# A change to a kernel

A Trainium2 kernel in raw Bass. Each change is traced through the code before it is run; then its result is given, and at the end why.

## The inputs

The reference program's inputs, by name, type and shape:

~~~text
x: float32 [1, 64, 128]
ctx_1024: float32 [1, 6272, 128]
L0_xattn_in_proj_weight: float32 [384, 128]
L0_xattn_in_proj_bias: float32 [384]
L0_xattn_out_proj_weight: float32 [128, 128]
L0_xattn_out_proj_bias: float32 [128]
L0_xattn_lambda_q1: float32 [4]
L0_xattn_lambda_k1: float32 [4]
L0_xattn_lambda_q2: float32 [4]
L0_xattn_lambda_k2: float32 [4]
L0_attn_w_q: float32 [128, 128]
L0_attn_w_k: float32 [128, 128]
L0_attn_w_v: float32 [128, 128]
L0_attn_w_o: float32 [128, 128]
L0_attn_rel_bias_table: float32 [32, 16]
L0_ffn_rw1: float32 [128, 512]
L0_ffn_rb1: float32 [512]
L0_ffn_rw2: float32 [512, 8]
L0_ffn_rb2: float32 [8]
L0_ffn_ew1: float32 [8, 128, 512]
L0_ffn_eb1: float32 [8, 512]
L0_ffn_ew2: float32 [8, 512, 128]
L0_ffn_eb2: float32 [8, 128]
~~~

## The kernel

This version passes the check below. Parts that the changes do not touch are left out, as marked.

~~~python
from contextlib import ExitStack
import numpy as np
import concourse.bass as bass
from concourse import mybir
F32 = mybir.dt.float32
F16 = mybir.dt.float16
U32 = mybir.dt.uint32
ALU = mybir.AluOpType
ACT = mybir.ActivationFunctionType
AX = mybir.AxisListType
P = 128
T = 64
S = 6272
D = 128
H = 16
HD = D // H
SUB = HD // 2
GROUPS = H // 2
GD = 2 * HD
BLK = 32
STK = 4 * GD
VW = HD + 1
KT = S // P
CHUNKS = 7
CK = S // CHUNKS
U = 2 * CHUNKS
UK = S // U
SCALE_IN = 16.0
MSCALE = SCALE_IN * SCALE_IN
MPAIR = float(np.array([MSCALE, MSCALE], np.float16).view(np.float32)[0])
EPS = 1e-5
LAMBDA_INIT = 0.8 - 0.6
E = 8
FH = 512
FC = FH // P
WSCALE = 16.0
N1 = FH + E * FH
N2 = E * FC * D
STAGE = 1024
N_BIAS = 6 * P
HALFROWS = 64
KROWS = 4 * HD
ROW0 = 32
MAX_ROW = (0, 96)
PAIRS = 13
NT = 4
COLS = 2 * T
RING = 3
PROBS = 8
KBUF = 3
CAUGHT_UP = 2
BIAS_AT = 4
SUMS_AT_ROW = (1, 2, 3, 4, 5, 6)
SUMS_AT = (11,)
UNITS_AT = ((1, 1, 1, 1, 1, 1, 2, 1, 1, 2, 1, 1), (1,) * 12, (0,) * 12)
VALUES_AT = ((0, 0, 0, 0, 2, 2, 1, 1, 1, 1, 1, 0), (2, 0, 1, 1, 1, 1, 1, 1, 1, 1, 1, 0), (2, 0, 1, 1, 1, 1, 1, 1, 1, 1, 1, 0))
SPLIT1 = 4 * CK
PER_SLOT = 2 * PAIRS + 1
LAST_E = PER_SLOT * GROUPS - 1
RING_BANK = []
# ... lines 61 to 63 left out
ORDER = [(x.rstrip("0123456789"), int(x.lstrip("kvmqx") or 0)) for x in (
    "k0 k1 x k2 q0 k3 q1 k4 k5 k6 m0 k7 m1 k8 v0 m2 k9 m3 k10 v1 m4 k11 m5 k12 v2 m6 k13 m7 v3 "
    "m8 v4 m9 v5 m10 v6 m11 v7 m12 v8 m13 v9 m14 m15").split()]
UNITS = [x for x in ORDER if x[0] in "kv"]
FIRST_PASS1 = sum(1 for x in ORDER[:ORDER.index(("m", 1))] if x[0] in "kv")
UNIT_BANK = []
# ... lines 70 to 72 left out
WARM = 8
V_BLOCKS = 10
LATE_V = [(40, 4), (44, 4), (48, 1)]
IDLE = (7, 4, 6, 4, 7, 18, 2, 3)
A_COLS = dict(x=D, ident=P, bk=1, bq=GROUPS, maskq=4, wk=D, wv=D, wq=GROUPS * STK)
A_FIRST = A_COLS["x"] + A_COLS["ident"] + 1 + GROUPS + 4
B_COLS = dict(sel=2 * VW, vb=1, bo=D, lamq=2 * SUB, lamk=2 * SUB, wo=D, awq=D, awk=D, awv=D, awo=2 * D,
              maskk=H // 2, maskh=2, tri=E * E, flip=P, rw2=FC * E, ident2=T)
D_COLS = dict(table=H, onehot=2 * T - 1, spread=E * T, biases=N_BIAS, ones=P, rb2=E)
def offsets(cols):
    out, at = {}, 0
    for k, n in cols.items():
        out[k] = (at, at + n)
        at += n
    return out, at
A_AT, A_N = offsets(A_COLS)
B_AT, B_N = offsets(B_COLS)
D_AT, D_N = offsets(D_COLS)
def perceiver_layer(nc, a_in, ctx_in, b_in, w1_in, w2_in, d_in, bias_scratch, kparts_dram, out):
    with ExitStack() as ctx:
        def sb(name, shape, dt=F32):
            return ctx.enter_context(nc.sbuf_tensor(name, shape, dt))
        def sem(name):
            return ctx.enter_context(nc.semaphore(name))
# ... lines 97 to 100 left out
        bparts = sb("bparts", [P, N_BIAS], F16)
        spread16 = sb("spread16", [P, E * T], F16)
# ... lines 103 to 120 left out
        w2p = ctxT[:, 0:N2].bitcast(F16).rearrange("p (a n) -> p a n", a=2)
# ... lines 122 to 151 left out
        kbd = sb("kbd", [P, H // 2, T])
# ... lines 153 to 156 left out
        ssub = sb("ssub", [P, H // 2, T])
# ... lines 158 to 166 left out
        lg = sb("lg", [T, E])
        gt = sb("gt", [T, E, E])
        eq = sb("eq", [T, E, E])
        eqt = sb("eqt", [T, E, E])
        ahead = sb("ahead", [T, E, E])
        rank = sb("rank", [T, E])
        lmx = sb("lmx", [T, 1])
        lsub = sb("lsub", [T, E])
        lexp = sb("lexp", [T, E])
        sel2 = sb("sel2", [T, E])
        den = sb("den", [T, 1])
        rden = sb("rden", [T, 1])
        gdiag = sb("gdiag", [T, E, T])
        gall = ssub
        unscale = sb("unscale", [T, P])
        hs = kst[:, 0, 0:4 * 2 * 8 * T].rearrange("p (b m n) -> p b m n", b=4, m=2)
        gated = kbd
        ysum = sb("ysum", [P, 2, T])
        y = sb("y", [T, D])
        def a_(k):
            return wa[:, A_AT[k][0]:A_AT[k][1]]
        def b_(k, n=P):
            return wb[0:n, B_AT[k][0]:B_AT[k][1]]
        def d_(k, n):
            return wd[0:n, D_AT[k][0]:D_AT[k][1]]
        ident = a_("ident")
        p1 = ctx.enter_context(nc.psum_tensor("p1", [P, 2, 2, 512], F32))
        ring = ctx.enter_context(nc.psum_tensor("ring", [P, RING, 512], F32))
        acc = ctx.enter_context(nc.psum_tensor("acc", [P, 512], F32))
        sums_ps = acc[:, 0:2 * COLS].rearrange("p (s n) -> p s n", s=2)
        a_in_s = sem("a_loaded")
        b_in_s = sem("b_loaded")
        d_in_s = sem("d_loaded")
        w_in = [sem(f"weights_staged{n}") for n in range(2)]
        w_scaled = sem("weights_scaled")
        w_high = sem("weights_high_part")
        w_split = sem("weights_split")
        unscale_set = sem("unscale_set")
        table_in = sem("spare_set")
        warm_set = sem("warm_set")
        kst_set = [sem(f"keys_constant_rows{n}") for n in range(KBUF)]
        ctx_in_s = [sem(f"ctx_loaded{c}") for c in range(CHUNKS)]
        kst0_in = [sem(f"keys0_stacked{c}") for c in range(CHUNKS)]
        kst1_in = [sem(f"keys1_stacked{n}") for n in range(2)]
        kst_in = [sem(f"keys_stacked{n}") for n in range(KBUF)]
        k_out = [sem(f"keys_spread{n}") for n in range(2)]
        wv_in = sem("wv_loaded")
        wq_in = sem("wq_loaded")
        pick_done = sem("permutation_done")
        wqp_done = sem("wq_permuted")
# ... lines 217 to 281 left out
        attn2_done = sem("self_attn_done")
        proj2_ps = sem("self_attention_in_psum")
        x2_done = sem("x2_done")
        hr_ps = sem("router_hidden_in_psum")
        hr_done = sem("router_hidden_done")
        lg_ps = sem("router_logits_in_psum")
        gate_s = sem("gate_steps")
        lexp_done = sem("router_exp_done")
        he_ps = sem("expert_hidden_in_psum")
        hs_done = sem("expert_hidden_done")
        eo_ps = sem("expert_out_in_psum")
        hl_done = sem("expert_hidden_low_done")
        gdiag_done = sem("gates_spread")
        gall_ps = sem("gates_in_psum")
        gall_done = sem("gates_on_all_partitions")
        gated_done = sem("gated_done")
        ysum_done = sem("mixture_summed")
        y_ps = sem("mixture_in_psum")
        y_done = sem("y_done")
        out_done = sem("out_written")
        rel_ps = sem("rel_in_psum")
        rel_sb = sem("rel_in_sbuf")
        rel_out = sem("rel_in_dram")
        rel_in = sem("rel_spread")
        block = ctx.enter_context(nc.Block())
        def entry(g, p, s):
            return PER_SLOT * g + 1 + 2 * p + s + (p == PAIRS - 1 and g < GROUPS - 1)
        def row_entry(g):
            return PER_SLOT * g - 2 if g else 0
        def stacked(g):
            return 32 * (g // KBUF + (g % KBUF == 2))
        def tiles_of(p):
            return range(NT * p, min(NT * p + NT, KT))
        def bank(i):
            return p1[:, i // 2, i % 2, :] if i < 4 else ring[:, i - 4, :] if i < 7 else acc[:, :]
        def rows(s):
            return slice(ROW0 + KROWS * s, ROW0 + KROWS * s + KROWS)
        def tile(s):
            return slice(HALFROWS * s, HALFROWS * s + HALFROWS)
        def by_rows(ap):
            return ap.rearrange("p (c s d a) -> p s d c a", c=2, s=2, a=2)
        po = bank(7)[:, 2 * COLS:2 * COLS + H * VW].rearrange("p (h v) -> p h v", h=H)
        x1_ps = bank(0)[0:T, 0:D]
        x2_ps = bank(4)[0:T, 2 * D:3 * D]
        y_bank = bank(5)[0:T, D:2 * D]
        sc = bank(6).rearrange("p (h k) -> p h k", h=H // 2)
        def q_psum(g0, g1):
            return bank(7 if g0 else 0)[:, T * g0:T * g1].rearrange("p (g t) -> p g t", g=g1 - g0)
        SPLITS = [(p, n, min(n + STAGE, total)) for p, total in enumerate((N1, N2)) for n in range(0, total, STAGE)]
        ALL_READ = LAST_E + 1
        def unit_read(engine, i):
            kind, u = UNITS[i]
            if kind == "v":
                engine.wait_ge(v_read, u + 1)
            elif u % 2 == 0:
                engine.wait_ge(klo_even, u // 2 + 1)
            else:
                engine.wait_ge(k_read, u + 1)
        def bank_read(engine, b, n=len(UNITS)):
            used = [i for i in range(n) if UNIT_BANK[i] == b]
            if used:
                unit_read(engine, used[-1])
        def sums(pe, g):
            pe.wait_ge(acc_saved, g + 1)
            for h in range(2):
                i = 2 * g + h
                last = pe.matmul(po[:, i, :], accs[:, g, COLS * h:COLS * h + COLS],
                                 b_("sel")[:, VW * h:VW * h + VW], start=False, stop=True, skip_group_check=True)
            return last
        def mixture_bias(pe, out, k, n0, n, start=True):
            pe.matmul(out[:, n0:n0 + n], bparts[:, P * k:P * k + P], spread16[:, n0:n0 + n], start=start, stop=False,
                      skip_group_check=True)
        def keep_clock(pe, n):
            for _ in range(n):
                pe.matmul(bank(3)[:, 0:P], warm[:, 0:P], warm[:, 0:P], start=True, stop=True)
        def add_to_bank(pe, out, x):
            pe.matmul(out, ident[0:T, 0:T], x, start=True, stop=False, skip_group_check=True)
        def split_products(pe, out, w, x):
            for wn in range(2):
                for xn_ in range(2):
                    last = pe.matmul(out, w(wn), x(xn_), start=False, stop=True, skip_group_check=True)
            return last
        def tail_pe(pe):
            sums(pe, GROUPS - 1).then_inc(po_ps, 1)
            pe.wait_ge(xbo_done, 1)
# ... lines 367 to 372 left out
            pe.wait_ge(attnT_done, 1)
            pe.matmul(x1_ps, attnT[:, :], b_("wo"), start=False, stop=True, skip_group_check=True).then_inc(proj1_ps, 1)
            pe.wait_ge(ring_read, ALL_READ)
            pe.wait_ge(rel_in, 32)
# ... lines 377 to 379 left out
            pe.wait_ge(xn_done, 2)
            pe.transpose(bank(5)[:, 0:T], xn[:, :], ident[0:T, 0:T]).then_inc(xnT_ps, 1)
            keep_clock(pe, IDLE[3])
            pe.wait_ge(xnT_done, 2)
            pe.matmul(bank(4)[:, 0:T], b_("awq"), x1T[:, 0, :], start=True, stop=True)
            pe.matmul(bank(2)[:, 0:T], b_("awk"), x1T[:, 0, :], start=True, stop=True).then_inc(qk_ps, 1)
            pe.wait_ge(x1_done, 1)
            pe.matmul(bank(7)[:, 0:D], x1T[:, :, :].rearrange("p a t -> p (a t)"), b_("awv"),
# ... lines 388 to 391 left out
            pe.matmul(bank(6), qTs[:, :, :].rearrange("p a t -> p (a t)"), kbd[:, :, :].rearrange("p h k -> p (h k)"),
                      start=False, stop=True, skip_group_check=True).then_inc(sc_ps, 1)
            add_to_bank(pe, x2_ps, x1[:, :])
            keep_clock(pe, IDLE[5])
# ... lines 396 to 414 left out
            pe.transpose(bank(2)[:, 0:2 * T], rspread[:, :, :, :].rearrange("p m h v -> p (m h v)"),
                         ident).then_inc(recT_ps, 1)
            keep_clock(pe, IDLE[7])
            pe.wait_ge(attn2_done, 1)
            for half in range(2):
                last = pe.matmul(x2_ps, attn2[:, half, :], b_("awo")[:, D * half:D * half + D], start=False,
                                 stop=(half == 1), skip_group_check=True)
            last.then_inc(proj2_ps, 1)
            pe.wait_ge(biases_split, 1)
            mixture_bias(pe, bank(6), 4, 0, FC * T)
            for b in range(4):
                mixture_bias(pe, bank(b), b, 0, 8 * T)
            mixture_bias(pe, bank(7), 5, 0, E // 2 * T)
            mixture_bias(pe, bank(6), 5, E // 2 * T, E // 2 * T, start=False)
            pe.wait_ge(xn_done, 3)
            pe.transpose(bank(4)[:, 0:T], xn[:, :], ident[0:T, 0:T]).then_inc(xnT_ps, 1)
            pe.wait_ge(x2_done, 1)
            add_to_bank(pe, y_bank, x2[:, :])
            pe.wait_ge(w_split, len(SPLITS))
            pe.wait_ge(xnT_done, 4)
            for f in range(FC):
                last = split_products(pe, bank(6)[:, T * f:T * f + T],
                                      lambda n: w1p[:, n, P * f:P * f + P], lambda n: x2T[:, n, :])
            last.then_inc(hr_ps, 1)
            def expert_hidden(b):
                for n in range(8):
                    k = FH + (8 * b + n) * P
                    last = split_products(pe, bank(b)[:, T * n:T * n + T],
                                          lambda m: w1p[:, m, k:k + P], lambda m: x2T[:, m, :])
                last.then_inc(he_ps, 1)
            def expert_out(b):
                pe.wait_ge(hl_done, b + 1)
                for n in range(8):
                    e, f = 2 * b + n // FC, n % FC
                    k = (e * FC + f) * D
                    last = split_products(pe, bank(7 if e < E // 2 else 6)[:, T * e:T * e + T],
                                          lambda m: w2p[:, m, k:k + D], lambda m: hs[:, b, m, T * n:T * n + T])
                return last
            expert_hidden(0)
            pe.wait_ge(hr_done, 1)
            pe.matmul(bank(5)[0:T, 0:E], d_("ones", 1)[:, 0:T], d_("rb2", 1), start=False, stop=False,
                      skip_group_check=True)
            for f in range(FC):
                last = pe.matmul(bank(5)[0:T, 0:E], hr[:, f, :], b_("rw2")[:, E * f:E * f + E],
                                 start=False, stop=(f == FC - 1), skip_group_check=True)
            last.then_inc(lg_ps, 1)
            for b in range(1, 4):
                expert_hidden(b)
            expert_out(0)
            expert_out(1).then_inc(eo_ps, 1)
            pe.wait_ge(gdiag_done, 1)
            pe.wait_ge(unscale_set, 1)
            pe.matmul(bank(4), unscale[:, :], gdiag[:, :, :].rearrange("p e t -> p (e t)"), start=True,
                      stop=True).then_inc(gall_ps, 1)
            expert_out(2)
            expert_out(3).then_inc(eo_ps, 1)
            for half in range(2):
                pe.wait_ge(ysum_done, half + 1)
                last = pe.matmul(y_bank, ysum[:, half, :], ident, start=False, stop=(half == 1), skip_group_check=True)
            last.then_inc(y_ps, 1)
        def tail_act(act):
            act.wait_ge(ln_s, 4 + 1)
            nc.scalar.copy(x1[:, :], x1_ps).then_inc(x1_done, 1)
            act.wait_ge(qk_ps, 1)
            for half in range(2):
                nc.scalar.activation(qTs[:, half, :], bank(4)[:, 0:T], ACT.Copy,
                                     scale=b_("maskh")[:, half:half + 1]).then_inc(qT_done, 1)
            act.wait_ge(vbd_zero, 1)
            act.wait_ge(v_ps, 1)
            for h2 in range(2):
                r = T * h2
                nc.scalar.copy(vbd[r:r + T, :, HD * h2:HD * h2 + HD],
                               bank(7)[r:r + T, 0:D].rearrange("p (n h v) -> p n h v", h=2, v=HD)[:, :, h2, :]
                               ).then_inc(vbd_done, 1)
            for n in range(2):
                act.wait_ge(ssub_done, n + 1)
                nc.scalar.activation(sexp[:, 4 * n:4 * n + 4, :], ssub[:, 4 * n:4 * n + 4, :],
                                     ACT.Exp).then_inc(sexp_done, 1)
            act.wait_ge(pT_ps, 2)
            nc.scalar.copy(pT[:, 2:4, :, :].rearrange("p a b t -> p (a b t)"),
                           bank(7)[:, 0:2 * P]).then_inc(pT1_done, 1)
            act.wait_ge(recT_ps, 1)
            nc.scalar.copy(recT[:, :, :].rearrange("p a t -> p (a t)"), bank(2)[:, 0:2 * T]).then_inc(recT_done, 1)
            act.wait_ge(ln_s, 8 + 1)
            nc.scalar.copy(x2[:, :], x2_ps).then_inc(x2_done, 1)
            act.wait_ge(hr_ps, 1)
            nc.scalar.activation(hr[:, :, :].rearrange("p f t -> p (f t)"), bank(6)[:, 0:FC * T], ACT.Relu,
                                 scale=1.0 / WSCALE).then_inc(hr_done, 1)
            for b in range(4):
                act.wait_ge(he_ps, b + 1)
                nc.scalar.activation(hs[:, b, 0, :], bank(b), ACT.Relu).then_inc(hs_done, 1)
                if b == 1:
                    act.wait_ge(gate_s, 3)
                    nc.scalar.activation(lexp[:, :], lsub[:, :], ACT.Exp).then_inc(lexp_done, 1)
            act.wait_ge(gall_ps, 1)
            nc.scalar.copy(gall[:, :, :].rearrange("p e t -> p (e t)"), bank(4)).then_inc(gall_done, 1)
        def deviation(pool, n):
            pool.wait_ge(ln_s, 4 * n + 3)
            nc.gpsimd.tensor_tensor(rstd[:, :], veps[:, :], power[:, :], ALU.pow).then_inc(ln_s, 1)
        def layer_norm(dve, x_ps, x, x_done, n):
            nc.vector.bn_stats(stats[:, :], x_ps).then_inc(ln_s, 1)
            dve.wait_ge(ln_s, 4 * n + 1)
            nc.vector.bn_aggr(mv[:, :], stats[:, :]).then_inc(ln_s, 1)
            dve.wait_ge(ln_s, 4 * n + 2)
            nc.vector.tensor_scalar(veps[:, :], mv[:, 1:2], EPS, None, ALU.add).then_inc(ln_s, 1)
            dve.wait_ge(x_done, 1)
            dve.wait_ge(ln_s, 4 * n + 4)
            nc.vector.tensor_scalar(xn[:, :], x, mv[:, 0:1], rstd[:, 0:1],
                                    ALU.subtract, ALU.mult).then_inc(xn_done, 1)
        def tail_dve(dve):
            dve.wait_ge(po_ps, 1)
# ... lines 526 to 528 left out
            nc.vector.scalar_tensor_tensor(out=o2[:, :, :], in0=po[:, :, 0:HD], scalar=coef[:, 0:1],
                                           in1=rec[:, :].unsqueeze(2).to_broadcast([P, H, HD]),
                                           op0=ALU.mult, op1=ALU.mult).then_inc(attn_done, 1)
            dve.wait_ge(attnT_ps, 1)
            nc.vector.tensor_scalar(attnT[:, :], bank(5)[:, 0:T], vbt[:, 0:1], None, ALU.add).then_inc(attnT_done, 1)
            dve.wait_ge(proj1_ps, 1)
            layer_norm(dve, x1_ps, x1[:, :], x1_done, 1)
            dve.wait_ge(xnT_ps, 2)
            nc.vector.tensor_copy(x1T[:, :, :],
                                  bank(5)[:, 0:T].unsqueeze(1).to_broadcast([P, 2, T])).then_inc(xnT_done, 1)
            dve.wait_ge(qk_ps, 1)
            nc.vector.tensor_tensor(kbd[:, :, :], bank(2)[:, 0:T].unsqueeze(1).to_broadcast([P, H // 2, T]),
                                    b_("maskk").unsqueeze(2).to_broadcast([P, H // 2, T]), ALU.mult).then_inc(qk_done, 1)
            dve.wait_ge(sc_ps, 1)
            nc.vector.tensor_reduce(smx[:, :], sc, AX.X, ALU.max).then_inc(smx_done, 1)
            dve.wait_ge(smx_done, 1)
            for n in range(2):
# ... lines 546 to 549 left out
            for n in range(2):
                dve.wait_ge(sexp_done, n + 1)
                nc.vector.tensor_reduce(ssum[:, 4 * n:4 * n + 4], sexp[:, 4 * n:4 * n + 4, :], AX.X,
                                        ALU.add).then_inc(ssum_done, 1)
                if n == 0:
                    dve.wait_ge(pT_ps, 1)
# ... lines 556 to 561 left out
            nc.vector.tensor_copy(rspread[:, :, 0:2, :], rec2[:, :].rearrange("p (m h) -> p m h", h=2)
                                  .unsqueeze(3).to_broadcast([P, 4, 2, HD])).then_inc(rspread_done, 1)
            dve.wait_ge(pv_ps, 1)
            dve.wait_ge(recT_done, 1)
            nc.vector.tensor_tensor(attn2[:, :, :].rearrange("p a t -> p (a t)"), bank(4)[:, 0:2 * T],
                                    recT[:, :, :].rearrange("p a t -> p (a t)"), ALU.mult).then_inc(attn2_done, 1)
            dve.wait_ge(proj2_ps, 1)
            layer_norm(dve, x2_ps, x2[:, :], x2_done, 2)
# ... lines 570 to 573 left out
            def low_hidden(b):
                dve.wait_ge(hs_done, b + 1)
                nc.vector.scalar_tensor_tensor(out=hs[:, b, 1, :], in0=bank(b), scalar=0.0, in1=hs[:, b, 0, :],
                                               op0=ALU.max, op1=ALU.subtract).then_inc(hl_done, 1)
            dve.wait_ge(lg_ps, 1)
            nc.vector.tensor_copy(lg[:, :], bank(5)[0:T, 0:E]).then_inc(gate_s, 1)
            dve.wait_ge(gate_s, 1)
            nc.vector.tensor_reduce(lmx[:, :], lg[:, :], AX.X, ALU.max).then_inc(gate_s, 1)
            dve.wait_ge(gate_s, 2)
            nc.vector.tensor_scalar(lsub[:, :], lg[:, :], lmx[:, 0:1], None, ALU.subtract).then_inc(gate_s, 1)
            other = lg[:, :].unsqueeze(1).to_broadcast([T, E, E])
            own = lg[:, :].unsqueeze(2).to_broadcast([T, E, E])
# ... lines 586 to 588 left out
            nc.vector.tensor_tensor(eqt[:, :, :].rearrange("p a b -> p (a b)"), eq[:, :, :].rearrange("p a b -> p (a b)"),
                                    b_("tri", T), ALU.mult).then_inc(gate_s, 1)
            dve.wait_ge(gate_s, 6)
            nc.vector.tensor_tensor(ahead[:, :, :], gt[:, :, :], eqt[:, :, :], ALU.add).then_inc(gate_s, 1)
            dve.wait_ge(gate_s, 7)
            nc.vector.tensor_reduce(rank[:, :], ahead[:, :, :], AX.X, ALU.add).then_inc(gate_s, 1)
            low_hidden(0)
            dve.wait_ge(gate_s, 8)
            dve.wait_ge(lexp_done, 1)
            nc.vector.scalar_tensor_tensor(out=sel2[:, :], in0=rank[:, :], scalar=2.0, in1=lexp[:, :],
                                           op0=ALU.is_lt, op1=ALU.mult).then_inc(gate_s, 1)
            dve.wait_ge(gate_s, 9)
            nc.vector.tensor_reduce(den[:, :], sel2[:, :], AX.X, ALU.add).then_inc(gate_s, 1)
            dve.wait_ge(gate_s, 10)
            nc.vector.reciprocal(rden[:, :], den[:, :]).then_inc(gate_s, 1)
            low_hidden(1)
            dve.wait_ge(gate_s, 11)
            nc.vector.scalar_tensor_tensor(
                out=gdiag[:, :, :], in0=sel2[:, :].unsqueeze(2).to_broadcast([T, E, T]), scalar=rden[:, 0:1],
                in1=ident[0:T, 0:T].unsqueeze(1).to_broadcast([T, E, T]), op0=ALU.mult, op1=ALU.mult
            ).then_inc(gdiag_done, 1)
            for b in range(2, 4):
                low_hidden(b)
            dve.wait_ge(gall_done, 1)
            for n in range(2):
                half = slice(E // 2 * n, E // 2 * n + E // 2)
                dve.wait_ge(eo_ps, n + 1)
                nc.vector.tensor_tensor(gated[:, half, :].rearrange("p e t -> p (e t)"),
                                        bank(7 - n)[:, E // 2 * T * n:E // 2 * T * (n + 1)],
                                        gall[:, half, :].rearrange("p e t -> p (e t)"), ALU.mult).then_inc(gated_done, 1)
                dve.wait_ge(gated_done, n + 1)
                nc.vector.tensor_reduce(ysum[:, n, :], gated[:, half, :].rearrange("p e t -> p t e"), AX.X,
                                        ALU.add).then_inc(ysum_done, 1)
            dve.wait_ge(y_ps, 1)
            nc.vector.tensor_copy(y[:, :], y_bank).then_inc(y_done, 1)
        def load_context(engine, c):
            engine.dma_start(ctxT[:, CK * c:CK * c + CK], ctx_in[:, CK * c:CK * c + CK]).then_inc(ctx_in_s[c], 16)
        @block.sync
        def _(sp):
            def stack_part(g, a, k0, k1, keys, done):
                dst = kst[ROW0 + a:ROW0 + 2 * KROWS:2, g % KBUF, k0:k1]
                src = keys[GD * g:GD * g + GD, a, k0:k1].unsqueeze(1).to_broadcast([GD, 2, k1 - k0])
                sp.dma_start(dst, src).then_inc(done, 16)
            def spread_keys(n):
                k0, k1 = SPLIT1 * n, (SPLIT1, S)[n]
                sp.dma_start(kparts_dram[:, :, k0:k1], kparts[:, :, k0:k1]).then_inc(k_out[n], 16)
            A_WV, A_WQ = A_AT["wv"][0], A_AT["wq"][0]
# ... lines 636 to 669 left out
            for half in range(2):
                src = bass.AP(bias_scratch.tensor, bias_scratch.offset + half * (H // 2) * n,
                              [[1, T], [n, H // 2], [1, T]])
                sp.dma_start(relb[T * half:T * half + T, :, :], src).then_inc(rel_in, 16)
            sp.wait_ge(y_done, 1)
            sp.dma_start(out, y[:, :]).then_inc(out_done, 16)
            sp.wait_ge(out_done, 16)
        @block.gpsimd
        def _(pool):
            nc.gpsimd.memset(power[:, :], -0.5).then_inc(power_set, 1)
            nc.gpsimd.memset(negmax[:, :, :].rearrange("p a n -> p (a n)"), 0.0).then_inc(nm_zero, 1)
            nc.gpsimd.memset(kst[:, 1, :].bitcast(F32), MPAIR).then_inc(kst_set[1], 1)
            pool.wait_ge(power_set, 1)
            deviation(pool, 0)
            pool.wait_ge(wq_in, 16)
            for g in range(1, GROUPS):
                nc.gpsimd.tensor_copy(wqp[:, STK * g:STK * g + STK].rearrange("p (s d c a) -> p s d c a", s=2, c=2, a=2),
                                      by_rows(a_("wq")[:, STK * g:STK * g + STK])).then_inc(wqp_done, 1)
            for u in range(1, U, 2):
                n = u // 2
                k = slice(UK * u, UK * u + UK)
                pool.wait_ge(k_read, u + 1)
                nc.gpsimd.tensor_copy(kparts[:, 0, k], kf[:, n % 2, :]).then_inc(khi_odd, 1)
                pool.wait_ge(khi_odd, n + 1)
                nc.gpsimd.tensor_tensor(kparts[:, 1, k], kf[:, n % 2, :], kparts[:, 0, k],
                                        ALU.subtract).then_inc(klo_odd, 1)
            pool.wait_ge(q_part, 1)
            nc.gpsimd.tensor_tensor(
                qraw[:, 1:GROUPS, :].rearrange("p g (a t) -> p g a t", a=2),
                qpart[:, 1:GROUPS, :].unsqueeze(2).to_broadcast([P, GROUPS - 1, 2, T]),
                msub[:, :].unsqueeze(1).unsqueeze(3).to_broadcast([P, GROUPS - 1, 2, T]),
                ALU.mult).then_inc(q_done, 1)
            nc.gpsimd.memset(kst[:, 2, :].bitcast(F32), MPAIR).then_inc(kst_set[2], 1)
            nc.gpsimd.memset(vall[:, :, :, :].rearrange("p t g (h v) -> p (t g h) v", v=VW)[:, :, HD:VW],
                             1.0).then_inc(ones_set, 1)
            nc.gpsimd.memset(vbd[:, :, :].rearrange("p a v -> p (a v)"), 0.0).then_inc(vbd_zero, 1)
            nc.gpsimd.memset(rspread[:, :, :, :].rearrange("p m h v -> p (m h v)"), 0.0).then_inc(rspread_zero, 1)
            nc.gpsimd.memset(unscale[:, :], 1.0 / WSCALE ** 2).then_inc(unscale_set, 1)
            for c in range(CHUNKS):
                pool.wait_ge(kst0_in[c], 32)
            for n in range(2):
                pool.wait_ge(k_out[n], 16)
                pool.wait_ge(kst1_in[n], 32)
            pool.wait_ge(unscale_set, 1)
            pool.wait_ge(v_read, V_BLOCKS + len(LATE_V))
            def load(n):
                p, k0, k1 = SPLITS[n]
                pool.dma_start(stage[:, n % 2, 0:k1 - k0], (w1_in, w2_in)[p][:, k0:k1]).then_inc(w_in[n % 2], 16)
            load(0)
            load(1)
            for n, (p, k0, k1) in enumerate(SPLITS):
                part = (w1p, w2p)[p]
                w = stage[:, n % 2, 0:k1 - k0]
                pool.wait_ge(w_in[n % 2], 16 * (n // 2 + 1))
                nc.gpsimd.tensor_scalar(w, w, WSCALE, None, ALU.mult).then_inc(w_scaled, 1)
                pool.wait_ge(w_scaled, n + 1)
                nc.gpsimd.tensor_copy(part[:, 0, k0:k1], w).then_inc(w_high, 1)
                pool.wait_ge(w_high, n + 1)
                nc.gpsimd.tensor_tensor(part[:, 1, k0:k1], w, part[:, 0, k0:k1], ALU.subtract).then_inc(w_split, 1)
                if n + 2 < len(SPLITS):
                    pool.wait_ge(w_split, n + 1)
                    load(n + 2)
            nb = N_BIAS - D
            both, low = slice(0, 2 * BLK), slice(BLK, 2 * BLK)
            pool.wait_ge(d_in_s, 16)
            pool.wait_ge(w_split, len(SPLITS))
            nc.gpsimd.memset(bparts[:, :].bitcast(U32), 0).then_inc(bias_s, 1)
            nc.gpsimd.memset(spread16[:, :].bitcast(U32), 0).then_inc(bias_s, 1)
            nc.gpsimd.tensor_scalar(bscaled[:, 0:nb], d_("biases", 2 * BLK)[:, 0:nb], WSCALE, None,
                                    ALU.mult).then_inc(bias_s, 1)
            nc.gpsimd.tensor_scalar(bscaled[:, nb:N_BIAS], d_("biases", 2 * BLK)[:, nb:N_BIAS], WSCALE ** 2, None,
                                    ALU.mult).then_inc(bias_s, 1)
            pool.wait_ge(bias_s, 4)
            nc.gpsimd.tensor_copy(spread16[both, :], d_("spread", 2 * BLK)).then_inc(bias_s, 1)
            nc.gpsimd.tensor_copy(bparts[both, :], bscaled[:, :]).then_inc(bias_s, 1)
            pool.wait_ge(bias_s, 6)
            nc.gpsimd.tensor_tensor(bparts[low, :], bscaled[low, :], bparts[low, :],
                                    ALU.subtract).then_inc(biases_split, 1)
            pool.wait_ge(biases_split, 1)
            for n in (1, 2):
                deviation(pool, n)
        @block.scalar
        def _(act):
            for c in range(2):
                load_context(act, c)
            act.wait_ge(table_in, 1)
            nc.scalar.activation(spare[:, :], spare[:, :], ACT.Exp)
            def save_values(t0, nt, src):
                dst = vall[:, t0:t0 + nt, :, :].rearrange("p t g (h v) -> p t (g h) v", v=VW)[:, :, :, 0:HD]
                nc.scalar.copy(dst, src.rearrange("p (t h v) -> p t h v", t=nt, v=HD)).then_inc(v_read, 1)
            act.wait_ge(wk_done, 2)
            for kind, u in ORDER:
                if kind in "kv":
                    i = UNITS.index((kind, u))
                    act.wait_ge(unit_full, i + 1)
                if kind == "k" and u % 2 == 0:
                    nc.scalar.activation(kparts[:, 0, UK * u:UK * u + UK], bank(UNIT_BANK[i])[:, 0:UK],
                                         ACT.Identity, bias=bk16[:, :]).then_inc(k_read, 1)
                elif kind == "k":
                    if u >= 4:
                        act.wait_ge(klo_odd, u // 2 - 1)
                    nc.scalar.activation(kf[:, u // 2 % 2, :], bank(UNIT_BANK[i])[:, 0:UK],
                                         ACT.Identity, bias=bk16[:, :]).then_inc(k_read, 1)
                elif kind == "v":
                    save_values(NT * u, NT, bank(UNIT_BANK[i]))
                elif (kind, u) == ("q", 1):
                    act.wait_ge(q_ps, 2)
                    act.wait_ge(qmask, 3)
                    nc.scalar.activation(qlow[:, 1:GROUPS, :], q_psum(1, GROUPS), ACT.Copy,
                                         scale=mlow16[:, 0:1]).then_inc(q_low, 1)
            def max_row(g):
                act.wait_ge(ring_full, row_entry(g) + 1)
                nc.scalar.copy(qmax[:, g % 2, :], bank(RING_BANK[row_entry(g)])[:, 0:COLS]).then_inc(ring_read, 1)
            def exponents(g, p):
                q = PAIRS * g + p
                n = len(tiles_of(p))
                for s in range(2):
                    e = entry(g, p, s)
                    act.wait_ge(ring_full, e + 1)
                    nc.scalar.activation(probs[:, q % PROBS, s, 0:n, :],
                                         bank(RING_BANK[e])[:, 0:n * COLS].rearrange("p (i n) -> p i n", n=COLS),
                                         ACT.Exp, scale=SUB ** -0.5 / MSCALE).then_inc(ring_read, 1)
            def save_sums(g):
                act.wait_ge(probs_free, PAIRS * (g + 1))
                nc.scalar.copy(accs[:, g, :], acc[:, 0:2 * COLS]
                               ).then_inc(acc_saved, 1)
            max_row(0)
            for g in range(GROUPS):
                for p in range(PAIRS):
# ... lines 799 to 801 left out
                    if g == 0 and p < len(LATE_V):
                        t0, nt = LATE_V[p]
                        act.wait_ge(unit_full, len(UNITS) + p + 1)
                        save_values(t0, nt, bank(7)[:, 0:nt * D])
                    if g > 0 and p == 0:
                        save_sums(g - 1)
                    if g == GROUPS - 1 and p == 5:
                        act.wait_ge(lam_s, 2)
                        nc.scalar.activation(lame[:, :], lamd[:, :], ACT.Exp).then_inc(lam_e, 1)
            save_sums(GROUPS - 1)
            tail_act(act)
        @block.vector
        def _(dve):
# ... lines 815 to 818 left out
            nc.vector.bn_stats(stats[:, :], a_("x")[0:T, :]).then_inc(ln_s, 1)
            nc.vector.tensor_scalar(bk16[:, :], a_("bk"), SCALE_IN, None, ALU.mult).then_inc(wk_done, 1)
            dve.wait_ge(ln_s, 1)
            nc.vector.bn_aggr(mv[:, :], stats[:, :]).then_inc(ln_s, 1)
            dve.wait_ge(ln_s, 2)
            nc.vector.tensor_scalar(veps[:, :], mv[:, 1:2], EPS, None, ALU.add).then_inc(ln_s, 1)
            nc.vector.tensor_copy(pick[:, :].rearrange("p (s d c a) -> p s d c a", s=2, c=2, a=2),
                                  by_rows(ident[:, 0:STK])).then_inc(pick_done, 1)
            nc.vector.tensor_scalar(wk16[:, :], a_("wk"), SCALE_IN, None, ALU.mult).then_inc(wk_done, 1)
            by_sub = ident[:, ROW0:ROW0 + 2 * KROWS].rearrange("p (s a r) -> p a s r", s=2, a=2)
            nc.vector.tensor_reduce(msub[:, :], by_sub, AX.XY, ALU.add).then_inc(qmask, 1)
            nc.vector.tensor_reduce(mlow[:, :], ident.rearrange("p (n c) -> p n c", c=4)[:, :, 2:4], AX.XY,
                                    ALU.add).then_inc(qmask, 1)
            dve.wait_ge(qmask, 2)
            nc.vector.tensor_scalar(mlow16[:, :], mlow[:, :], SCALE_IN, None, ALU.mult).then_inc(qmask, 1)
            dve.wait_ge(ln_s, 4)
            nc.vector.tensor_scalar(xn[:, :], a_("x")[0:T, :], mv[:, 0:1], rstd[:, 0:1],
                                    ALU.subtract, ALU.mult).then_inc(xn_done, 1)
            def split_queries(g0, g1, done):
                nc.vector.scalar_tensor_tensor(out=qpart[:, g0:g1, :], in0=q_psum(g0, g1), scalar=SCALE_IN,
                                               in1=qlow[:, g0:g1, :], op0=ALU.mult, op1=ALU.subtract).then_inc(done, 1)
            def chunk_max(n):
                g, u = n // U, n % U
                dve.wait_ge(p1_full, n + 1)
                nc.vector.tensor_reduce(mx[:, g % 2, :, u], p1[:, n % 2, :, 0:UK], AX.X, ALU.max).then_inc(p1_empty, 1)
                if u == U - 1:
                    dve.wait_ge(p1_empty, n + 1)
                    if g > 1:
                        dve.wait_ge(ring_read, row_entry(g - 2) + 1)
                    nc.vector.tensor_reduce(negmax[:, g % 2, MAX_ROW[0]:MAX_ROW[1] + 1:MAX_ROW[1] - MAX_ROW[0]],
                                            mx[:, g % 2, :, :], AX.X, ALU.max, negate=True).then_inc(m_ready, 1)
            dve.wait_ge(nm_zero, 1)
            for kind, u in ORDER:
# ... lines 852 to 905 left out
            def project_keys(u):
                i = UNITS.index(("k", u))
                bank_read(pe, UNIT_BANK[i], i)
                pe.wait_ge(ctx_in_s[u // 2], 16)
                pe.matmul(bank(UNIT_BANK[i])[:, 0:UK], wk16[:, :], ctxT[:, UK * u:UK * u + UK],
                          start=True, stop=True).then_inc(unit_full, 1)
            def project_values(t0, nt, dst):
                if t0 == 0:
                    pe.wait_ge(wv_in, 16)
                for t in range(nt):
                    k = P * (t0 + t)
                    last = pe.matmul(dst[:, P * t:P * t + P], ctxT[:, k:k + P], a_("wv"), start=True, stop=True)
                last.then_inc(unit_full, 1)
            def project_queries(g0, g1):
                for g in range(g0, g1):
                    for s in range(2):
                        c = STK * g + KROWS * s
                        last = pe.matmul(q_psum(g0, g1)[rows(s), g - g0, :], wqp[:, c:c + KROWS], xnT[:, :], start=False, stop=True,
                                         skip_group_check=True)
                last.then_inc(q_ps, 1)
# ... lines 926 to 959 left out
            def entry_free(e):
                used = [n for n in range(e) if RING_BANK[n] == RING_BANK[e]]
                if used:
                    pe.wait_ge(ring_read, used[-1] + 1)
                elif RING_BANK[e] < 4:
                    pe.wait_ge(p1_empty, U * GROUPS)
                else:
                    bank_read(pe, RING_BANK[e])
            def logits(g, p, s, i):
                t = NT * p + i
                return pe.matmul(bank(RING_BANK[entry(g, p, s)])[:, COLS * i:COLS * i + COLS],
                                 kst[tile(s), g % KBUF, P * t:P * t + P], qmax[tile(s), g % 2, :],
                                 start=True, stop=True)
# ... lines 973 to 1030 left out
            def units(n):
                nonlocal issued
                for _ in range(min(n, U * GROUPS - issued)):
                    pass1(issued)
                    issued += 1
            def next_values(n):
                for _ in range(n):
                    values(*waiting.pop(0))
# ... lines 1039 to 1090 left out
def _buckets():
    half, exact, far = 16, 8, 128
    out = []
    for d in range(1 - T, T):
        n = abs(d)
        large = exact + int(np.float32(np.log(np.float32(max(n, 1)) / np.float32(exact)))
                            / np.float32(np.log(far / exact)) * np.float32(half - exact))
        out.append((half if d > 0 else 0) + (n if n < exact else min(large, half - 1)))
    return out
def _pack(cols, total, rows, parts):
    a = np.zeros((rows, total), np.float32)
    for k, v in parts.items():
        a[0:v.shape[0], cols[k][0]:cols[k][1]] = v
    return a
def kernel(**inputs):
# ... lines 1106 to 1108 left out
    L = "L0_"
# ... lines 1110 to 1131 left out
    b = _pack(B_AT, B_N, P, dict(
        sel=sel, vb=inb[2 * D:, None], ident2=np.tile(np.eye(T), (2, 1)),
# ... lines 1134 to 1155 left out
    args = [nc.dram_tensor(k, v.shape, F32, kind="ExternalInput").ap() for k, v in arrays.items()]
    scratch = nc.dram_tensor("relative_bias", (H, 2 * T - 1), F32, kind="Internal").ap()
    kparts = nc.dram_tensor("key_parts", (D, 2, S), F16, kind="Internal").ap()
    out = nc.dram_tensor("out_dram", (T, D), F32, kind="ExternalOutput").ap()
# ... lines 1160 to 1163 left out
~~~

## The check

Each version is built for the chip and then run in the instruction-level simulator with its race detector on. The run must end, and the outputs must be finite and agree with the reference within bounds. A version can fail by a data race, a semaphore race, a deadlock, NaN or inf, wrong values, a read of memory that it has not written, or a refusal by the build. The simulator fills memory that was never written with NaN and refuses most reads of bytes that still belong to an earlier tile.

## Change 1, to the kernel above

~~~diff
--- before.py
+++ after.py
@@ -176,12 +176,10 @@
         sel2 = sb("sel2", [T, E])
         den = sb("den", [T, 1])
         rden = sb("rden", [T, 1])
-        gdiag = sb("gdiag", [T, E, T])
-        gall = ssub
-        unscale = sb("unscale", [T, P])
+        gates = sb("gates", [T, E])
+        gate2 = sb("gate2", [P, E // 2])
         hs = kst[:, 0, 0:4 * 2 * 8 * T].rearrange("p (b m n) -> p b m n", b=4, m=2)
-        gated = kbd
-        ysum = sb("ysum", [P, 2, T])
+        ymix = sb("ymix", [P, D])
         y = sb("y", [T, D])
         def a_(k):
             return wa[:, A_AT[k][0]:A_AT[k][1]]
@@ -201,7 +199,6 @@
         w_scaled = sem("weights_scaled")
         w_high = sem("weights_high_part")
         w_split = sem("weights_split")
-        unscale_set = sem("unscale_set")
         table_in = sem("spare_set")
         warm_set = sem("warm_set")
         kst_set = [sem(f"keys_constant_rows{n}") for n in range(KBUF)]
@@ -291,11 +288,10 @@
         hs_done = sem("expert_hidden_done")
         eo_ps = sem("expert_out_in_psum")
         hl_done = sem("expert_hidden_low_done")
-        gdiag_done = sem("gates_spread")
-        gall_ps = sem("gates_in_psum")
-        gall_done = sem("gates_on_all_partitions")
-        gated_done = sem("gated_done")
-        ysum_done = sem("mixture_summed")
+        gates_done = sem("gates_done")
+        gate2_ps = sem("gates_by_expert_in_psum")
+        gate2_done = sem("gates_by_expert_done")
+        ymix_done = sem("mixture_summed")
         y_ps = sem("mixture_in_psum")
         y_done = sem("y_done")
         out_done = sem("out_written")
@@ -324,6 +320,9 @@
         x1_ps = bank(0)[0:T, 0:D]
         x2_ps = bank(4)[0:T, 2 * D:3 * D]
         y_bank = bank(5)[0:T, D:2 * D]
+        gate2_bank = bank(4)[:, 0:E // 2]
+        def two_experts(n):
+            return bank(7 if n < 2 else 6)[:, D * n:D * n + D]
         sc = bank(6).rearrange("p (h k) -> p h k", h=H // 2)
         def q_psum(g0, g1):
             return bank(7 if g0 else 0)[:, T * g0:T * g1].rearrange("p (g t) -> p g t", g=g1 - g0)
@@ -424,8 +423,9 @@
             mixture_bias(pe, bank(6), 4, 0, FC * T)
             for b in range(4):
                 mixture_bias(pe, bank(b), b, 0, 8 * T)
-            mixture_bias(pe, bank(7), 5, 0, E // 2 * T)
-            mixture_bias(pe, bank(6), 5, E // 2 * T, E // 2 * T, start=False)
+            for n in range(4):
+                pe.matmul(two_experts(n), spread16[:, 2 * T * n:2 * T * n + 2 * T], bparts[:, P * 5:P * 5 + P],
+                          start=(n == 0), stop=False, skip_group_check=True)
             pe.wait_ge(xn_done, 3)
             pe.transpose(bank(4)[:, 0:T], xn[:, :], ident[0:T, 0:T]).then_inc(xnT_ps, 1)
             pe.wait_ge(x2_done, 1)
@@ -444,12 +444,15 @@
                 last.then_inc(he_ps, 1)
             def expert_out(b):
                 pe.wait_ge(hl_done, b + 1)
-                for n in range(8):
-                    e, f = 2 * b + n // FC, n % FC
-                    k = (e * FC + f) * D
-                    last = split_products(pe, bank(7 if e < E // 2 else 6)[:, T * e:T * e + T],
-                                          lambda m: w2p[:, m, k:k + D], lambda m: hs[:, b, m, T * n:T * n + T])
-                return last
+                for f in range(FC):
+                    for hn in range(2):
+                        for wn in range(2):
+                            for e in range(2):
+                                n = FC * e + f
+                                k = (FC * 2 * b + n) * D
+                                last = pe.matmul(two_experts(b)[T * e:T * e + T, :], hs[:, b, hn, T * n:T * n + T],
+                                                 w2p[:, wn, k:k + D], start=False, stop=True, skip_group_check=True)
+                last.then_inc(eo_ps, 1)
             expert_hidden(0)
             pe.wait_ge(hr_done, 1)
             pe.matmul(bank(5)[0:T, 0:E], d_("ones", 1)[:, 0:T], d_("rb2", 1), start=False, stop=False,
@@ -461,17 +464,16 @@
             for b in range(1, 4):
                 expert_hidden(b)
             expert_out(0)
-            expert_out(1).then_inc(eo_ps, 1)
-            pe.wait_ge(gdiag_done, 1)
-            pe.wait_ge(unscale_set, 1)
-            pe.matmul(bank(4), unscale[:, :], gdiag[:, :, :].rearrange("p e t -> p (e t)"), start=True,
-                      stop=True).then_inc(gall_ps, 1)
+            expert_out(1)
+            pe.wait_ge(gates_done, 1)
+            for e in range(2):
+                last = pe.matmul(gate2_bank[T * e:T * e + T, :], ident[0:T, 0:T],
+                                 gates[:, :].rearrange("p (n e) -> p e n", e=2)[:, e, :], start=True, stop=True)
+            last.then_inc(gate2_ps, 1)
             expert_out(2)
-            expert_out(3).then_inc(eo_ps, 1)
-            for half in range(2):
-                pe.wait_ge(ysum_done, half + 1)
-                last = pe.matmul(y_bank, ysum[:, half, :], ident, start=False, stop=(half == 1), skip_group_check=True)
-            last.then_inc(y_ps, 1)
+            expert_out(3)
+            pe.wait_ge(ymix_done, 4)
+            pe.matmul(y_bank, b_("ident2"), ymix[:, :], start=False, stop=True, skip_group_check=True).then_inc(y_ps, 1)
         def tail_act(act):
             act.wait_ge(ln_s, 4 + 1)
             nc.scalar.copy(x1[:, :], x1_ps).then_inc(x1_done, 1)
@@ -506,8 +508,6 @@
                 if b == 1:
                     act.wait_ge(gate_s, 3)
                     nc.scalar.activation(lexp[:, :], lsub[:, :], ACT.Exp).then_inc(lexp_done, 1)
-            act.wait_ge(gall_ps, 1)
-            nc.scalar.copy(gall[:, :, :].rearrange("p e t -> p (e t)"), bank(4)).then_inc(gall_done, 1)
         def deviation(pool, n):
             pool.wait_ge(ln_s, 4 * n + 3)
             nc.gpsimd.tensor_tensor(rstd[:, :], veps[:, :], power[:, :], ALU.pow).then_inc(ln_s, 1)
@@ -603,22 +603,20 @@
             nc.vector.reciprocal(rden[:, :], den[:, :]).then_inc(gate_s, 1)
             low_hidden(1)
             dve.wait_ge(gate_s, 11)
-            nc.vector.scalar_tensor_tensor(
-                out=gdiag[:, :, :], in0=sel2[:, :].unsqueeze(2).to_broadcast([T, E, T]), scalar=rden[:, 0:1],
-                in1=ident[0:T, 0:T].unsqueeze(1).to_broadcast([T, E, T]), op0=ALU.mult, op1=ALU.mult
-            ).then_inc(gdiag_done, 1)
+            nc.vector.tensor_scalar(gates[:, :], sel2[:, :], rden[:, 0:1], 1.0 / WSCALE ** 2,
+                                    ALU.mult, ALU.mult).then_inc(gates_done, 1)
             for b in range(2, 4):
                 low_hidden(b)
-            dve.wait_ge(gall_done, 1)
-            for n in range(2):
-                half = slice(E // 2 * n, E // 2 * n + E // 2)
+            dve.wait_ge(gate2_ps, 1)
+            nc.vector.tensor_copy(gate2[:, :], gate2_bank).then_inc(gate2_done, 1)
+            dve.wait_ge(gate2_done, 1)
+            dve.wait_ge(eo_ps, 1)
+            nc.vector.tensor_scalar(ymix[:, :], two_experts(0), gate2[:, 0:1], None, ALU.mult).then_inc(ymix_done, 1)
+            for n in range(1, 4):
                 dve.wait_ge(eo_ps, n + 1)
-                nc.vector.tensor_tensor(gated[:, half, :].rearrange("p e t -> p (e t)"),
-                                        bank(7 - n)[:, E // 2 * T * n:E // 2 * T * (n + 1)],
-                                        gall[:, half, :].rearrange("p e t -> p (e t)"), ALU.mult).then_inc(gated_done, 1)
-                dve.wait_ge(gated_done, n + 1)
-                nc.vector.tensor_reduce(ysum[:, n, :], gated[:, half, :].rearrange("p e t -> p t e"), AX.X,
-                                        ALU.add).then_inc(ysum_done, 1)
+                dve.wait_ge(ymix_done, n)
+                nc.vector.scalar_tensor_tensor(out=ymix[:, :], in0=two_experts(n), scalar=gate2[:, n:n + 1], in1=ymix[:, :],
+                                               op0=ALU.mult, op1=ALU.add).then_inc(ymix_done, 1)
             dve.wait_ge(y_ps, 1)
             nc.vector.tensor_copy(y[:, :], y_bank).then_inc(y_done, 1)
         def load_context(engine, c):
@@ -704,13 +702,11 @@
                              1.0).then_inc(ones_set, 1)
             nc.gpsimd.memset(vbd[:, :, :].rearrange("p a v -> p (a v)"), 0.0).then_inc(vbd_zero, 1)
             nc.gpsimd.memset(rspread[:, :, :, :].rearrange("p m h v -> p (m h v)"), 0.0).then_inc(rspread_zero, 1)
-            nc.gpsimd.memset(unscale[:, :], 1.0 / WSCALE ** 2).then_inc(unscale_set, 1)
             for c in range(CHUNKS):
                 pool.wait_ge(kst0_in[c], 32)
             for n in range(2):
                 pool.wait_ge(k_out[n], 16)
                 pool.wait_ge(kst1_in[n], 32)
-            pool.wait_ge(unscale_set, 1)
             pool.wait_ge(v_read, V_BLOCKS + len(LATE_V))
             def load(n):
                 p, k0, k1 = SPLITS[n]
~~~

### Trace

1. Hunks in order.
- Buffers: `gdiag`, `gall`, `unscale`, `gated`, `ysum` go; `gates` [64,8], `gate2` [128,4], `ymix` [128,128] come.
- Semaphores: `unscale_set` and the gdiag/gall/gated/ysum ones go; `gates_done`, `gate2_ps`, `gate2_done`, `ymix_done` come.
- Views: `gate2_bank` is bank 4, columns 0 to 3; `two_experts(n)` is bank 7 columns 0-127 and 128-255 for n=0,1, and bank 6 columns 256-383 and 384-511 for n=2,3.
- PE: output biases with operands swapped, into banks 7 and 6.
- PE: `expert_out` with tokens on partitions, and `eo_ps` incremented after each of the four calls.
- PE: two gate matmuls into bank 4; one final matmul with `ident2`.
- ACT: the `gall` copy is removed.
- DVE: `gates`, copy of `gate2`, four multiply-adds into `ymix`.
- Pool: the `unscale` memset and its wait are removed.

2. Do the swapped biases have the right shape and bits? The stationary operand is `spread16[:, 128n:128n+128]` and the moving one `bparts[:, 640:768]`, so the output is [128,128]: row 64e+t, column d. It is the transpose of the old product. For n=0, `start=True` clears bank 7; n=1 finds clear bits at columns 128-255 and overwrites. For n=2,3 bank 6 was cleared by `mixture_bias(pe, bank(6), 4, 0, FC * T)` with start, which wrote only columns 0-255, so columns 256-511 are overwritten. Later accumulation needs these bits set on all four quadrants, and M=128 sets them. Closed.

3. Does `expert_out` index correctly? For b=0, f=0: e=0 gives n=0, k=0; e=1 gives n=4, k=512. For b=2, f=1, e=1: n=5, k=(16+5)*128=2688, which equals (expert 5, f 1): (5*4+1)*128. Last: b=3, f=3, e=1: n=7, k=31*128=3968, ending at 4096=N2. The stationary operand is `hs[:, b, hn, T*n:T*n+T]` [128,64], the moving one `w2p[:, wn, k:k+D]` [128,128], and the output has 64 partitions starting at 0 or 64, both legal column positions. All four part products are present. Every matmul has `start=False`, so none clears a bit. The values are right.

4. Are the hidden values ready? `pe.wait_ge(hl_done, b + 1)` follows DVE's wait on `hs_done`, so both halves of `hs` for block b are written. `w_split` was awaited earlier. Closed.

5. Is the gate path right? DVE waits `gate_s` 11, so `sel2` and `rden` exist; `gates` is sel2*rden/256, which removes the weight scale squared. PE waits `gates_done`. The view `"p (n e) -> p e n"` at e picks experts e, 2+e, 4+e, 6+e, so `gate2[64e+t, n]` holds expert 2n+e. Both matmuls use K=64, M=64, N=4 and start in their own quadrants, so the second clears nothing of the first.

6. Is bank 4 free then? Its latest readers are the `x2_ps` readers and the reads of the transposed `xn`. PE already waited `x2_done` and `xnT_done` 4. DVE's statistics of `x2_ps` precede xn, and PE waited `xn_done` 3. The gate copy waits `gate2_ps`, and the PE writes nothing to bank 4 afterwards. Closed.

7. Can DVE read bank 7 while PE writes it? After `eo_ps` 1, PE may still be in `expert_out(1)`, which writes bank 7 columns 128-255, while the first `tensor_scalar` reads columns 0-127. The question matters because the Trainium skill (PSUM page) says that two engines on one bank and quadrant collide even at disjoint columns, and that such accesses must be ordered by bank. Before that read, however, stands `dve.wait_ge(gate2_ps, 1)`. The gate matmuls come after `expert_out(1)` on PE, and the TensorE page states that matmuls complete in program order. So both bank 7 calls are finished. The n=1 read of bank 7 is covered too; `expert_out(2)` and `expert_out(3)` write only bank 6. Closed.

8. Can DVE read bank 6 while PE writes it? PE queue: `expert_out(2)`, whose last matmul raises `eo_ps` to 3, then `expert_out(3)`. The latter's only wait is `hl_done` >= 4. That is raised by `low_hidden(3)`, which DVE issued before its wait on `gate2_ps`; it does not depend on any read of `two_experts(2)`. So PE goes straight on with 32 matmuls into bank 6 columns 384-511, partitions 0-63 and 64-127 in turn.
DVE at n=2: `dve.wait_ge(eo_ps, 3)`, `dve.wait_ge(ymix_done, 2)`, then `scalar_tensor_tensor` with `in0=two_experts(2)`, reading bank 6 columns 256-383 on all 128 partitions. Neither wait says anything about `expert_out(3)`; that needs `eo_ps` 4, which DVE awaits only at n=3. In the other direction PE waits for `ymix_done` 4 only after `expert_out(3)`. Nothing orders the read against the writes. They share bank 6 and all four quadrants.

9. Do they overlap in practice? When `expert_out(2)` runs its 32 matmuls, DVE has only the copy and two 128-column operations to do, so it is most likely already waiting at `eo_ps` 3. It is then released exactly as `expert_out(3)` begins. The old code raised `eo_ps` to 2 only after `expert_out(3)`, and its first reading was of bank 7, so it kept the banks apart. The split increment removed this.

10. Could other semaphores close it? `eo_ps` has one incrementer, the PE, with values 1 to 4 in order. `ymix_done` 2 comes from DVE itself. No transitive path reaches the end of `expert_out(3)`. The conflict stands.

11. Remaining places. `ymix` is read and rewritten in place with `ymix_done` n between, so same-engine order is safe. Each DVE operation has only one PSUM tensor. `b_("ident2")` is [128,64], two stacked identities, giving y[t,d] as the sum of both halves; `y_bank` was started with x2 and its bits are set. The K=128 `ymix` operand is fully written. All waits are reachable, so no deadlock.

12. Does the removed Pool wait matter? `pool.wait_ge(unscale_set, 1)` guarded `unscale` and incidentally Pool progress. The placement of `stage` is in left-out lines, and no verdict rests on it. The waits on `k_out`, `kst1_in` and `v_read` remain.

13. Weighing: arithmetic, bits, shapes and gates hold. The one fault met is at n=2: DVE's read of bank 6 columns 256-383 against PE's `expert_out(3)` writes in the same bank and quadrants, unordered on every schedule. The forecast is a PSUM bank conflict reported as a data race.

Verdict before the run: it fails with a data race (chance of passing: 6 in 100).

### Result

The version failed with a data race.

~~~text
PsumBankConflict: PSUM bank conflict (core 0): DVE READ(ring) and the earlier PE WRITE(ring) both use PSUM bank 6, partitions 0-31, and nothing orders them: the earlier instruction is PE instruction #1912 and engine DVE is only synchronized with PE instructions through #1885.
Prior Instruction I-3723 :  PE Matmult out=[dt.float32@ring_set+1408:[[1536, 64], [1, 128]]] in=[dt.float16@ctxT_set+7552:[[12544, 128], [1, 128]], dt.float16@kst_set+3264:[[18816, 128], [1, 64]]] start_tensor_calc=False stop_tensor_calc=True tile_size=(128, 64) tile_position=(0, 0) 
Current Instruction I-1242 : DVE TensorScalarPtr wait:S[mixture_summed]>=2 out=[dt.float32@ymix_set:[[128, 128], [1, 128]]] in=[dt.float32@ring_set+1280:[[1536, 128], [1, 128]], dt.float32@gate2_set+2:[[4, 128], [1, 1]], dt.float32@ymix_set:[[128, 128], [1, 128]]] op0=AluOpType.mult reverse0=False op1=AluOpType.add reverse1=False apply_transpose=False is_tensor_scalar_addr=False is_scalar_tensor_tensor=True is_tensor_tensor_scan=False negate_second_output=False  update:S[mixture_summed]++1
~~~

## Trying a fix

Step 8 found this fault: the DVE read at `ring_set+1280` is `two_experts(2)`, the PE write at `ring_set+1408` belongs to `expert_out(3)`, and both lie in bank 6. The n=2 read needs `eo_ps` 4; bank 7 is already covered by `gate2_ps`.

~~~diff
--- before.py
+++ after.py
@@ -614,5 +614,5 @@
             nc.vector.tensor_scalar(ymix[:, :], two_experts(0), gate2[:, 0:1], None, ALU.mult).then_inc(ymix_done, 1)
             for n in range(1, 4):
-                dve.wait_ge(eo_ps, n + 1)
+                dve.wait_ge(eo_ps, 2 if n == 1 else 4)
                 dve.wait_ge(ymix_done, n)
                 nc.vector.scalar_tensor_tensor(out=ymix[:, :], in0=two_experts(n), scalar=gate2[:, n:n + 1], in1=ymix[:, :],
~~~

At n=2 DVE now waits until the last matmul of `expert_out(3)` has raised `eo_ps` to 4, so no PE write to bank 6 remains. No deadlock follows: `expert_out(3)` needs only `hl_done` 4, raised earlier on DVE, and PE awaits `ymix_done` only afterwards. The remaining risk is a later fault that the stop hid, in the final matmul into `y_bank` or in the values; steps 2, 3, 5 and 11 make that small. Chance of passing: 92 in 100.

The patched version passed the check.

The pass confirms that ordering the n=2 read after `expert_out(3)` closes the conflict; the patched version was not run on a chip. It cures the fault with no more order than the shared bank needs. It gives up the overlap of that read with `expert_out(3)`: no wait now uses `eo_ps` 3, and the wait for `eo_ps` 1 is already implied by `gate2_ps`.

## Why change 1 failed

The deciding rule, on the PSUM page of the Trainium skill, is order by bank and quadrant, even at disjoint columns. By that page overlapping accesses raise `PSUM_COLLISION` on the chip and readers mostly get wrong data; not run there. Before the change `eo_ps` rose only after `expert_out(1)` and `expert_out(3)`, each time after the last PE write to the bank then read.

The trace in hindsight. The forecast was right. Step 8 decided it, and steps 7 and 10 hold.

Step 1 is false in "four multiply-adds into `ymix`": the code has one multiply (`tensor_scalar`) and three multiply-adds from `for n in range(1, 4)`. Nothing rested on it.

Step 9 says that DVE "has only the copy and two 128-column operations to do". `expert_out(2)` waits for `hl_done` 3, so `low_hidden(3)` may still be ahead of them on DVE. Its "most likely already waiting" is a guess that the message does not settle, and the verdict needs only the missing order. Step 12 leaves the placement of `stage` to left-out lines, and the verdict does not use it. Its statement that Pool's wait "guarded `unscale`" is wrong for the printed lines: the only printed reader of `unscale` is a PE matmul, and the PE's own `pe.wait_ge(unscale_set, 1)` guarded it.

To carry over. When a completion increment is split so that a reader can start on part of a PSUM bank, check whether a later group of the producer writes the same bank and quadrants, at whatever columns, and which wait orders that group and the read.
